# Two-layer graph network: weighted message passing, then edge-softmax attention

A Trainium2 kernel in Tile, and a series of changes to it. Each change is traced through the code, then its result is given.

The 200000 edges are cut into 391 groups of at most 512, and each group works on a window of 128 node rows with one-hot matmuls on TensorE. Layer 0 adds weighted messages into three DRAM tables by indirect DMA; `project` then forms the query, key and value tables. `layer1` runs iterations t = 0 to 403 as a software pipeline: `similarity(t)`, `aggregate(t - 11)` and `store_agg(t - 12)`, with softmax and merge steps filed in `todo` by iteration and position. `store_agg` writes a window's 126 inner rows to `AG` and its two edge rows to `PR`; the merge blocks then rescale the `PR` rows, sum equal destinations and add them into `AG`, sending repeats to trash rows from `N` on. Tile derives the semaphores from the recorded accesses to each tile and DRAM table, and `output` reads the first `N` rows of `AG`.

## The inputs

The reference program's inputs, by name, type and shape:

~~~text
x: float32 [12500, 256]
src: int32 [200000]
dst: int32 [200000]
edge_weight: float32 [200000]
edge_weight1: float32 [200000, 1]
L0_gnn_weight: float32 [256, 256]
L1_gnn_Wq: float32 [256, 256]
L1_gnn_bq: float32 [256]
L1_gnn_Wk: float32 [256, 256]
L1_gnn_bk: float32 [256]
L1_gnn_Wv: float32 [256, 256]
L1_gnn_bv: float32 [256]
L1_gnn_Wo: float32 [256, 256]
L1_gnn_bo: float32 [256]
~~~

## The kernel

This version passes the check below. Parts that the changes do not touch are left out, as marked.

~~~python
from contextlib import ExitStack
import concourse.bass as bass
from concourse import mybir
from concourse.masks import make_identity
F32 = mybir.dt.float32
I32 = mybir.dt.int32
U8 = mybir.dt.uint8
I16 = mybir.dt.int16
ALU = mybir.AluOpType
AF = mybir.ActivationFunctionType
AX = mybir.AxisListType
PSUM = bass.MemoryType.PSUM
DRAM = bass.MemoryType.DRAM
N, E, D, H, DH = 12500, 200000, 256, 8, 32
P = 128
G = 512
W = G // P
NG = (E + G - 1) // G
NBLK = (NG + P - 1) // P
TAIL = E - (NG - 1) * G
NCH = 3
NB = 8
LAG = NB + 3
PRE = 3
ZC = 20
C2 = 4
PRE0, MSB = 2, 6
SB = 4
SMT = ((-1, 0), (1, 1), (1, 2), (2, 2), (3, 0), (3, 0), (3, 2), (3, 2), (3, 2), (4, 0))
def chain(g, w):
    if g < C2:
        return 1 + w % 2
    return (g * W + w) % NCH
NBT = (NG + NB - 1) // NB
NP, NJ, CB, CJ = 125, 100, 2, 4
NEG = -3.0e38
EPS = 1e-5
SW = 125
SCALE = float(DH) ** -0.5
def blk(g):
    return g // P, g % P
class Gnn:
    def __init__(self, tc, ins, out):
        self.tc, self.nc, self.i, self.out = tc, tc.nc, ins, out
    def consts(self, cp):
        nc = self.nc
        self.ident = cp.tile([P, P], F32, name="ident")
        make_identity(nc, self.ident)
        it = cp.tile([P, P], I32, name="it")
        nc.gpsimd.iota(it, pattern=[[1, P]], base=0, channel_multiplier=0)
        self.iof = cp.tile([P, P], F32, name="iof")
        nc.vector.tensor_copy(self.iof, it)
        ic = cp.tile([P, 1], I32, name="ic")
        nc.gpsimd.iota(ic, pattern=[[1, 1]], base=0, channel_multiplier=1)
        self.pcol = cp.tile([P, 1], F32, name="pcol")
        nc.vector.tensor_copy(self.pcol, ic)
        self.npcol = cp.tile([P, 1], F32, name="npcol")
        nc.vector.tensor_scalar(self.npcol, self.pcol, -1.0, None, op0=ALU.mult)
        self.trash = cp.tile([P, 1], F32, name="trash")
        nc.vector.tensor_scalar(self.trash, self.pcol, float(N), None, op0=ALU.add)
        self.lower = cp.tile([P, P], F32, name="lower")
        nc.vector.tensor_scalar(self.lower, self.iof, self.pcol, None, op0=ALU.is_lt)
        nb = NB * H
        self.selg = cp.tile([nb, NB], F32, name="selg")
        self.selh = cp.tile([nb, H], F32, name="selh")
        nc.vector.tensor_reduce(self.selg, self.ident[:nb, :nb].rearrange("p (g h) -> p g h", h=H), op=ALU.add, axis=AX.X)
        nc.vector.tensor_reduce(self.selh, self.ident[:nb, :nb].rearrange("p (g h) -> p h g", h=H), op=ALU.add, axis=AX.X)
        self.eps = cp.tile([P, 1], F32, name="eps")
        nc.vector.memset(self.eps, EPS)
    def load_group_rows(self, t, v, b, pad):
        nc = self.nc
        if b < NBLK - 1:
            nc.sync.dma_start(t, v[b * P * G:(b + 1) * P * G].rearrange("(p e) -> p e", e=G))
            return
        r = NG - 1 - b * P
        s = b * P * G
        nc.vector.memset(t, 0.0 if t.dtype == F32 else 0)
        nc.sync.dma_start(t[:r], v[s:s + r * G].rearrange("(p e) -> p e", e=G))
        nc.sync.dma_start(t[r:r + 1, :TAIL], v[s + r * G:E][None, :])
        if pad:
            nc.sync.dma_start(t[r:r + 1, TAIL:, None],
                              bass.AP(tensor=v.tensor, offset=v.offset + E - 1, ap=[[1, 1], [0, G - TAIL], [1, 1]]))
    def cols(self, rows, ng, outs):
        nc = self.nc
        pc = self.tp.tile([P, W, P], F32, name="tps")
        for w in range(W):
            nc.tensor.transpose(pc[:, w, :ng], rows[:ng, w * P:(w + 1) * P], self.ident[:ng, :ng])
        for o in outs:
            nc.scalar.copy(o[:, :ng, :].rearrange("p g w -> p w g"), pc[:, :, :ng])
    def prep_a(self, b):
        nc, cp, wp = self.nc, self.kp, self.wp
        ng = min(P, NG - b * P)
        di = wp.tile([P, G], I32, name="di", bufs=1)
        self.load_group_rows(di, self.i["dst"], b, True)
        ei = wp.tile([P, G], F32, name="ei", bufs=1)
        self.load_group_rows(ei, self.i["edge_weight"], b, False)
        si = wp.tile([P, G], I32, name="si", bufs=1)
        self.load_group_rows(si, self.i["src"], b, True)
        sh = wp.tile([P, G], I16, name="sh", bufs=1)
        nc.vector.tensor_copy(sh, si)
        nc.sync.dma_start(self.SR[b * P:b * P + ng], sh[:ng])
        df = self.k0.tile([P, G], F32, name=f"df{b}")
        nc.vector.tensor_copy(df, di)
        self.df[b] = df
        gb = cp.tile([P, 4], F32, name=f"gb{b}")
# ... lines 106 to 109 left out
        gi = cp.tile([P, 4], I32, name=f"gi{b}")
        nc.vector.tensor_copy(gi, gb)
        self.gb[b], self.gi[b] = gb, gi
        l0 = self.k0.tile([P, G], F32, name=f"l0{b}")
        nc.vector.tensor_scalar(l0, df, gb[:, 0:1], None, op0=ALU.subtract)
        self.l0r[b] = l0
        sf = wp.tile([P, G], F32, name="sf", bufs=1)
        nc.vector.tensor_copy(sf, si)
        c = [self.k0.tile([P, P, W], F32, name=f"c{k}{b}") for k in range(3)]
        ci = cp.tile([P, P, W], I32, name=f"ci{b}")
        self.cols(sf, ng, [c[0], ci])
        self.cols(l0, ng, [c[1]])
        self.cols(ei, ng, [c[2]])
        self.csf[b], self.cl0[b], self.cew[b], self.csi[b] = c[0], c[1], c[2], ci
    def layernorm_relu(self, xt, h, r=P):
        nc, wp = self.nc, self.wp
        st = wp.tile([P, 6], F32, name="st")
        nc.vector.bn_stats(st[:r], xt[:r])
        mv = wp.tile([P, 2], F32, name="mv")
        nc.vector.bn_aggr(mv[:r], st[:r])
        sd = wp.tile([P, 2], F32, name="sd")
        nc.scalar.activation(sd[:r, 0:1], mv[:r, 1:2], AF.Sqrt, bias=self.eps[:r])
        nc.vector.reciprocal(sd[:r, 0:1], sd[:r, 0:1])
        nc.vector.scalar_tensor_tensor(sd[:r, 1:2], mv[:r, 0:1], -1.0, sd[:r, 0:1], op0=ALU.mult, op1=ALU.mult)
        nc.scalar.activation(h[:r], xt[:r], AF.Relu, bias=sd[:r, 1:2], scale=sd[:r, 0:1])
    def load_l0(self, g):
        nc, wp = self.nc, self.wp
        b, p = blk(g)
        v = nc.sync.value_load(self.gi[b][p:p + 1, 0:1], min_val=0, max_val=N - P)
        xt = wp.tile([P, D], F32, name="xt", bufs=PRE0 + 2)
        nc.sync.dma_start(xt, self.i["x"][bass.ds(v, P), :])
        sr = wp.tile([P, W, P], I16, name="sr", bufs=PRE0 + 2)
        nc.sync.dma_start(sr.rearrange("p w e -> p (w e)"),
                          bass.AP(tensor=self.SR.tensor, offset=self.SR.offset + g * G, ap=[[0, P], [1, G]]))
        self.ld[g] = xt, sr
    def group_l0(self, g):
        nc, wp = self.nc, self.wp
        b, p = blk(g)
        xt, sr = self.ld.pop(g)
        h = wp.tile([P, D], F32, name="h")
        self.layernorm_relu(xt, h)
        pt = self.tp.tile([P, 2, P], F32, name="pt", bufs=1)
        for k in range(2):
            nc.tensor.transpose(pt[:, k], h[:, k * P:(k + 1) * P], self.ident)
        ht = wp.tile([P, 2, P], F32, name="ht")
        nc.scalar.copy(ht, pt)
        ph = self.tp.tile([P, D], F32, name="ph", bufs=1)
        for k in range(2):
            nc.tensor.matmul(ph, ht[:, k], self.w0[:, k], start=(k == 0), stop=(k == 1))
        hw = wp.tile([P, D], F32, name="hw")
        nc.scalar.copy(hw, ph)
        S = wp.tile([P, W, P], F32, name="S")
        nc.vector.tensor_tensor(S, sr, self.csf[b][:, p, :, None].to_broadcast([P, W, P]), op=ALU.is_equal)
        oh = wp.tile([P, W, P], F32, name="oh")
        cnt = wp.tile([P, W], F32, name="cnt")
        scr = wp.tile([P, P], F32, name="scr")
        for w in range(W):
            nc.vector.scalar_tensor_tensor(oh[:, w], self.iof, self.cl0[b][:, p, w:w + 1],
                                           self.cew[b][:, p, w:w + 1].to_broadcast([P, P]),
                                           op0=ALU.is_equal, op1=ALU.mult)
            nc.vector.scalar_tensor_tensor(scr, S[:, w], 1.0, self.lower, op0=ALU.mult, op1=ALU.mult,
                                           accum_out=cnt[:, w:w + 1])
        tr = wp.tile([P, W], F32, name="tr")
        nc.vector.tensor_scalar(tr, cnt, 0.0, self.trash, op0=ALU.is_gt, op1=ALU.mult)
        idx = wp.tile([P, W], I32, name="idx", bufs=MSB)
        nc.vector.tensor_tensor(idx, tr, self.csf[b][:, p], op=ALU.max)
        pct = self.tp.tile([P, W, P], F32, name="pct", bufs=2)
        for w in range(W):
            nc.tensor.matmul(pct[:, w], oh[:, w], S[:, w], start=True, stop=True)
        ct = wp.tile([P, W, P], F32, name="ct")
        nc.scalar.copy(ct, pct)
        ms = wp.tile([P, W, D], F32, name="ms", bufs=MSB)
        for a in range(W // 2):
            pm = self.tp.tile([P, 2, D], F32, name="pm", bufs=2)
# ... lines 184 to 186 left out
        for w in range(W):
            t = self.A[chain(g, w)]
            nc.gpsimd.indirect_dma_start(
                out=t, out_offset=bass.IndirectOffsetOnAxis(ap=idx[:, w:w + 1], axis=0),
                in_=ms[:, w], in_offset=None, compute_op=ALU.add)
    def init_table(self, k, eng):
        nc = self.nc
        t = self.A[k]
        tv = t[:N].rearrange("(p a) d -> p (a d)", p=NP)
        xv = self.i["x"].rearrange("(p a) d -> p (a d)", p=NP)
        n = NJ // ZC * D
        for j in range(ZC):
            s = slice(j * n, (j + 1) * n)
            yield lambda s=s: eng.dma_start(tv[:, s], self.z[:NP, :n] if k else xv[:, s])
        yield lambda: eng.dma_start(t[N:], self.zrow)
    def zero_agg(self, z, eng):
        w = D + H
        q, m = divmod(N + P, P)
        nz = z.shape[1] // w
        av = self.AG[:P * q].rearrange("(p j) d -> p (j d)", p=P)
        for j in range(0, q, nz):
            n = min(nz, q - j)
            yield lambda j=j, n=n: eng.dma_start(av[:, j * w:(j + n) * w], z[:, :n * w])
        yield lambda: eng.dma_start(self.AG[P * q:], z[:m, :w])
    def prep_b(self):
        nc, cp, wp = self.nc, self.kp, self.wp
        self.wt = {}
        for n in ("q", "k", "v", "o"):
            raw = wp.tile([P, 2, D], F32, name="wraw", bufs=1)
            nc.sync.dma_start(raw, self.i["L1_gnn_W" + n].rearrange("(a p) i -> p a i", p=P))
            pw = self.tp.tile([P, 2, D], F32, name="pm", bufs=2)
# ... lines 218 to 221 left out
            if n in "kv":
                if n == "k":
                    self.wkv = self.wk.tile([P, 2, 2 * D], F32, name="wkv", bufs=1)
                o = self.wkv[:, :, (n == "v") * D:(n == "v") * D + D]
            else:
                t = (cp if n == "o" else self.wk).tile([P, 2, D], F32, name="wt" + n, bufs=1)
# ... lines 228 to 230 left out
        self.bias = self.wk.tile([P, 4, D], F32, name="bias", bufs=1)
        for k, n in enumerate(("k", "v", "q", "o")):
            v = self.i["L1_gnn_b" + n]
            nc.sync.dma_start(self.bias[:, k], bass.AP(tensor=v.tensor, offset=v.offset, ap=[[0, P], [1, D]]))
    def rows(self, t, c, n):
        return t[:N].rearrange("(p j) d -> p j d", p=NP)[:, c * n:(c + 1) * n]
    def project(self):
        nc, wp, tp = self.nc, self.wp, self.tp
        X, KV, Q, HT = {}, {}, {}, {}
        def head(i):
            c, j = divmod(i, CB)
            if j == 0:
                a = [wp.tile([NP, CB, D], F32, name=f"a{k}") for k in range(NCH)]
                for k in range(NCH):
                    nc.sync.dma_start(a[k], self.rows(self.A[k], c, CB))
                x1 = X[c] = wp.tile([NP, CB, D], F32, name="x1")
                nc.vector.tensor_add(x1, a[1], a[2])
                nc.vector.tensor_add(x1, x1, a[0])
                xb = wp.tile([NP, CB, D], F32, name="xb")
                nc.gpsimd.tensor_add(xb, x1, self.bias[:NP, 3][:, None, :].to_broadcast([NP, CB, D]))
                nc.gpsimd.dma_start(self.rows(self.x1b, c, CB), xb)
                KV[c] = wp.tile([NP, CB, 2 * D], F32, name="kvo")
                Q[c] = wp.tile([NP, CB, D], F32, name="qo")
            h = wp.tile([P, D], F32, name="h", bufs=4)
            self.layernorm_relu(X[c][:, j], h, NP)
            pt = tp.tile([P, 2, P], F32, name="pt", bufs=2)
            for k in range(2):
                nc.tensor.transpose(pt[:, k, :NP], h[:NP, k * P:(k + 1) * P], self.ident[:NP, :NP])
            ht = HT[i] = wp.tile([P, 2, P], F32, name="ht", bufs=3)
            nc.scalar.copy(ht[:, :, :NP], pt[:, :, :NP])
        def tail(i):
            c, j = divmod(i, CB)
            ht = HT.pop(i)
            pkv = tp.tile([P, 2 * D], F32, name="pkv", bufs=2)
            pq = tp.tile([P, D], F32, name="pq", bufs=2)
# ... lines 266 to 297 left out
    def prep_s(self, b):
# ... lines 299 to 302 left out
        pi = wp.tile([P, G], I32, name="pi", bufs=1)
        self.load_prev_rows(pi, self.i["dst"], b)
        pf = wp.tile([P, G], F32, name="pf", bufs=1)
        nc.vector.tensor_copy(pf, pi)
        ne = wp.tile([P, 1], F32, name="ne")
        nc.vector.tensor_tensor(ne, base, last, op=ALU.not_equal)
        isl = wp.tile([P, G], F32, name="isl", bufs=1)
        nc.vector.tensor_scalar(isl, df, last, ne, op0=ALU.is_equal, op1=ALU.mult)
        sl = wp.tile([P, G], F32, name="sl", bufs=1)
        nc.vector.tensor_scalar(sl, df, base, None, op0=ALU.subtract)
        bad = wp.tile([P, G], F32, name="bad", bufs=1)
        nc.vector.scalar_tensor_tensor(bad, sl, float(P - 2), isl, op0=ALU.is_gt, op1=ALU.is_gt)
        t = wp.tile([P, G], F32, name="t", bufs=1)
# ... lines 316 to 318 left out
        su = wp.tile([P, G], U8, name="su", bufs=1)
        nc.vector.tensor_copy(su, sl)
        nc.sync.dma_start(self.SL[b * P:b * P + ng], su[:ng])
        nc.vector.tensor_scalar(sl, sl, -1.0, None, op0=ALU.mult)
        self.nsl[b] = self.kp.tile([P, P, W], F32, name=f"nsl{b}")
        self.cols(sl, ng, [self.nsl[b]])
        mk = wp.tile([P, G + 4], F32, name="mk", bufs=1)
        nc.vector.tensor_tensor(t, pf, df, op=ALU.not_equal)
        nc.vector.tensor_scalar(mk[:, :G], t, NEG, None, op0=ALU.mult)
        nc.vector.memset(mk[:, 0:1], NEG)
        nc.vector.memset(mk[:, G:], NEG)
# ... lines 330 to 338 left out
    def load_last(self, b):
        nc = self.nc
        t = self.ql[b] = self.wp.tile([P, D], F32, name=f"ql{b}", bufs=1)
        nc.gpsimd.indirect_dma_start(out=t, out_offset=None, in_=self.Q,
                                     in_offset=bass.IndirectOffsetOnAxis(ap=self.gi[b][:, 2:3], axis=0))
    def load_l1(self, g):
        nc, wp = self.nc, self.wp
        b, p = blk(g)
        i = g % SB
        if i == 0:
            ns = min(SB, NG - g)
            qt = wp.tile([P, SB, D], F32, name="qt")
            sl = wp.tile([P, SB, G], U8, name="slt")
            nc.sync.dma_start(qt[P - 1:P, :ns], self.ql[b][p:p + ns])
            nc.sync.dma_start(sl[:, :ns].rearrange("p g e -> p (g e)"),
                              bass.AP(tensor=self.SL.tensor, offset=self.SL.offset + g * G, ap=[[0, P], [1, ns * G]]))
            self.sb[g // SB] = qt, sl
        qt, sl = self.sb[g // SB]
        v = self.base[g] = nc.sync.value_load(self.gi[b][p:p + 1, 1:2], min_val=0, max_val=N - 1)
        nc.sync.dma_start(qt[:P - 1, i], self.Q[bass.ds(v, P - 1), :])
        kv = wp.tile([P, W, 2 * D], F32, name="kvt", bufs=LAG + PRE + 1)
        for w in range(W):
            nc.gpsimd.indirect_dma_start(out=kv[:, w], out_offset=None, in_=self.KV,
                                         in_offset=bass.IndirectOffsetOnAxis(ap=self.csi[b][:, p, w:w + 1], axis=0))
        self.ld[g] = qt[:, i], sl[:, i], kv
    def onehot_t(self, g):
        nc = self.nc
        oht = self.wp.tile([P, W, P], F32, name="oht")
        sl = self.ld[g][1].rearrange("p (w e) -> p w e", w=W)
        nc.scalar.activation(oht, sl, AF.Abs, bias=self.npcol)
        nc.scalar.activation(oht, oht, AF.Relu, bias=1.0, scale=-1.0)
        self.oht[g] = oht
    def onehot(self, g):
        nc = self.nc
        b, p = blk(g)
        oh = self.wp.tile([P, W, P], F32, name="oh")
        for w in range(W):
            nc.scalar.activation(oh[:, w], self.iof, AF.Abs, bias=self.nsl[b][:, p, w:w + 1])
        nc.scalar.activation(oh, oh, AF.Relu, bias=1.0, scale=-1.0)
        self.oh[g] = oh
    def similarity(self, g):
        nc, wp, tp = self.nc, self.wp, self.tp
        i = g % NB
        qt, _, kv = self.ld[g]
        oht = self.oht.pop(g)
        if i == 0:
            self.sim[g // NB] = wp.tile([P, W, NB, H], F32, name="sim")
        sim = self.sim[g // NB]
        pr = wp.tile([P, W, D], F32, name="pr", bufs=1)
        for a in range(2):
            pq = tp.tile([P, 2, D], F32, name="pq", bufs=3)
            for c in range(2):
                nc.tensor.matmul(pq[:, c], oht[:, 2 * a + c], qt, start=True, stop=True)
            nc.vector.tensor_mul(pr[:, 2 * a:2 * a + 2], pq, kv[:, 2 * a:2 * a + 2, :D])
        nc.vector.tensor_reduce(sim[:, :, i, :], pr.rearrange("p w (h d) -> p w h d", h=H), op=ALU.add, axis=AX.X)
    def softmax_steps(self, k):
        nc, wp, tp = self.nc, self.wp, self.tp
        nb = min(NB, NG - k * NB)
        R = nb * H
        T = {}
        def masks():
            mk = T["mk"] = wp.tile([NB * H, G + 4], F32, name="mkt", bufs=1)
            nc.sync.dma_start(mk[:R], bass.AP(tensor=self.MK.tensor, offset=self.MK.offset + k * NB * (G + 4),
                                              ap=[[G + 4, nb], [0, H], [1, G + 4]]))
        def to_rows():
            sim = self.sim.pop(k)
            ps = T["ps"] = tp.tile([NB * H, G], F32, name="ps", bufs=1)
            for w in range(W):
                nc.tensor.transpose(ps[:R, w * P:(w + 1) * P], sim[:, w, :nb].rearrange("p g h -> p (g h)"), self.ident)
        def fwd():
            f = T["f"] = wp.tile([NB * H, G], F32, name="f", bufs=1)
            nc.vector.tensor_tensor_scan(f[:R], T["mk"][:R, :G], T["ps"][:R], NEG, op0=ALU.add, op1=ALU.max)
        def bwd():
            m = T["m"] = wp.tile([NB * H, G], F32, name="m", bufs=1)
            nc.vector.tensor_tensor_scan(m[:R, ::-1], T["mk"][:R, 1:G + 1][:, ::-1], T["f"][:R, ::-1], NEG,
                                         op0=ALU.add, op1=ALU.max)
        def sub():
            nc.vector.tensor_sub(T["f"][:R], T["ps"][:R], T["m"][:R])
            w = T["w"] = wp.tile([NB * H, NB, 2], F32, name="pmw", bufs=2)
            nc.vector.tensor_tensor(w[:R], self.selg[:R, :, None].to_broadcast([R, NB, 2]),
                                    T["m"][:R, None, ::G - 1].to_broadcast([R, NB, 2]), op=ALU.mult)
        def exp():
            e = T["e"] = wp.tile([NB * H, G], F32, name="e", bufs=1)
            nc.scalar.activation(e[:R], T["f"][:R], AF.Exp, scale=SCALE)
        def ends():
            pe = T["pe"] = tp.tile([H, NB * 2], F32, name="pe", bufs=1)
            nc.tensor.matmul(pe, self.selh[:R], T["w"][:R].rearrange("p g c -> p (g c)"), start=True, stop=True)
        def ends_out():
            nc.scalar.copy(self.pm[:, k * NB * 2:(k + 1) * NB * 2], T["pe"])
        def to_cols():
            pp = T["pp"] = tp.tile([P, W, NB, H], F32, name="pp", bufs=1)
            for w in range(W):
                nc.tensor.transpose(pp[:, w, :nb].rearrange("p g h -> p (g h)"), T["e"][:R, w * P:(w + 1) * P],
                                    self.ident[:R, :R])
        def evac():
            pb = self.pb[k] = wp.tile([P, W, NB, H], F32, name="pb")
            nc.scalar.copy(pb[:, :, :nb], T["pp"][:, :, :nb])
        return masks, to_rows, fwd, bwd, sub, exp, to_cols, evac, ends, ends_out
    def weigh(self, g):
        nc, wp = self.nc, self.wp
        kv = self.ld.pop(g)[2]
        pbi = self.pb[g // NB][:, :, g % NB]
        pv = wp.tile([P, W, D + H], F32, name="pv")
        nc.vector.tensor_tensor(pv[:, :, :D].rearrange("p w (h d) -> p w h d", h=H),
                                kv[:, :, D:].rearrange("p w (h d) -> p w h d", h=H),
                                pbi[:, :, :, None].to_broadcast([P, W, H, DH]), op=ALU.mult)
        nc.scalar.copy(pv[:, :, D:], pbi)
        self.pv[g] = pv
    def aggregate(self, g):
        nc, wp, tp = self.nc, self.wp, self.tp
        oh, pv = self.oh.pop(g), self.pv.pop(g)
        pg = tp.tile([P, D + H], F32, name="pg", bufs=2)
        ne = TAIL if g == NG - 1 else G
        nw = (ne + P - 1) // P
        for w in range(nw):
            r = min(P, ne - w * P)
            nc.tensor.matmul(pg, oh[:r, w], pv[:r, w], start=(w == 0), stop=(w == nw - 1))
        self.pg[g] = pg
    def store_agg(self, g):
        nc = self.nc
        i = g % SB
        if i == 0:
            self.ag = self.wp.tile([P, SB, D + H], F32, name="ag")
        ag = self.ag
        nc.scalar.copy(ag[:, i], self.pg.pop(g))
        nc.sync.dma_start(self.AG[bass.ds(self.base.pop(g) + 1, P - 2), :], ag[1:P - 1, i])
        if i == SB - 1 or g == NG - 1:
            nc.sync.dma_start(self.PR[2 * (g - i):2 * g + 2].rearrange("(g c) d -> c g d", c=2), ag[::P - 1, :i + 1])
    def layer1(self):
        self.ld, self.sim, self.pb, self.oht, self.oh, self.pv, self.pg = {}, {}, {}, {}, {}, {}, {}
        self.ql, self.sb, self.base = {}, {}, {}
        todo = {}
        for b in range(1, NBLK):
            todo[b * P - SB - PRE, 0] = [lambda b=b: self.load_last(b)]
        self.load_last(0)
        for k in range(NBT):
            t = min(k * NB + NB - 1, NG - 1)
            for (dt, pos), f in zip(SMT, self.softmax_steps(k)):
                todo.setdefault((t + dt, pos), []).append(f)
        for key, f in self.merge_steps():
            todo.setdefault(key, []).append(f)
        for g in range(PRE):
            self.load_l1(g)
        self.onehot_t(0)
        for t in range(NG + LAG + 2):
            u = t - LAG
            if t + PRE < NG:
                self.load_l1(t + PRE)
            if t + 1 < NG:
                self.onehot_t(t + 1)
            if 0 <= u < NG:
                self.weigh(u)
            if 0 <= u + 1 < NG:
                self.onehot(u + 1)
            for f in todo.get((t, 0), []):
                f()
            if t < NG:
                self.similarity(t)
            for f in todo.get((t, 1), []):
                f()
            if 0 <= u < NG:
                self.aggregate(u)
            for f in todo.get((t, 2), []):
                f()
            if 0 <= u - 1 < NG:
                self.store_agg(u - 1)
    def merge_steps(self):
        nc, wp, tp = self.nc, self.wp, self.tp
        NR = 2 * NG
        KB = (NR + P - 1) // P
        KF = NR // P
        pd = self.PD
        T = {}
        def big():
            return wp.tile([P, W * 2 * D], F32, name="kvt", bufs=LAG + PRE + 1)
        def size(k):
            return min(P, NR - k * P)
        def loads():
            b = big()
            pdr, S = b[:, :KB * P], b[:, KB * P:2 * KB * P].rearrange("p (k e) -> p k e", k=KB)
            pdc = wp.tile([P, KB], F32, name="pdc", bufs=1)
            nc.sync.dma_start(pdr, bass.AP(tensor=pd.tensor, offset=pd.offset, ap=[[0, P], [1, KB * P]]))
            nc.sync.dma_start(pdc[:, :, None], bass.AP(tensor=pd.tensor, offset=pd.offset, ap=[[1, P], [P, KB], [1, 1]]))
            T.update(pdr=pdr, S=S, pdc=pdc)
        def same():
            pdr, S, pdc = T["pdr"], T["S"], T["pdc"]
            cnt = wp.tile([P, KB], F32, name="cntm", bufs=1)
            tr = wp.tile([P, KB], F32, name="trm", bufs=1)
            scr = wp.tile([P, P], F32, name="scrm", bufs=1)
            T["idx"] = wp.tile([P, KB], I32, name="idxm", bufs=1)
            for k in range(KB):
                nc.vector.tensor_scalar(S[:, k], pdr[:, k * P:(k + 1) * P], pdc[:, k:k + 1], None, op0=ALU.is_equal)
                nc.vector.scalar_tensor_tensor(scr, S[:, k], 1.0, self.lower, op0=ALU.mult, op1=ALU.mult,
                                               accum_out=cnt[:, k:k + 1])
            nc.vector.tensor_scalar(tr, cnt, 0.0, self.trash, op0=ALU.is_gt, op1=ALU.mult)
            nc.vector.tensor_tensor(T["idx"], tr, pdc, op=ALU.max)
            b = big()
# ... lines 536 to 538 left out
            nc.vector.tensor_tensor(mk[:, 1:NR], pdr[:H, 1:NR], pdr[:H, :NR - 1], op=ALU.not_equal)
            nc.vector.tensor_scalar(mk[:, 1:NR], mk[:, 1:NR], NEG, None, op0=ALU.mult)
            T.update(mk=mk, f=f)
        def load_rows():
            T["rt"] = big()[:, :KB * (D + H)].rearrange("p (k d) -> p k d", k=KB)
            for k in range(KF):
                nc.sync.dma_start(T["rt"][:, k], self.PR[k * P:(k + 1) * P])
        def factors():
            mk, f = T["mk"], T["f"]
            pm = self.pm[:, :NR]
            m = T["m"] = big()[:H, :NR]
            nc.vector.tensor_tensor_scan(f, mk[:, :NR], pm, NEG, op0=ALU.add, op1=ALU.max)
            nc.vector.tensor_tensor_scan(m[:, ::-1], mk[:, 1:][:, ::-1], f[:, ::-1], NEG, op0=ALU.add, op1=ALU.max)
            nc.vector.tensor_sub(f, pm, m)
            nc.scalar.activation(m, f, AF.Exp, scale=SCALE)
        def factor_cols():
            pf = T["pf"] = tp.tile([P, KB, H], F32, name="pe", bufs=1)
            fc = T["fc"] = wp.tile([P, KB, H], F32, name="fc", bufs=1)
            for k in range(KB):
                r = size(k)
                nc.tensor.transpose(pf[:r, k], T["m"][:, k * P:k * P + r], self.ident[:H, :H])
            nc.scalar.copy(fc[:, :KF], pf[:, :KF])
            if KF < KB:
                nc.scalar.copy(fc[:size(KF), KF], pf[:size(KF), KF])
        def load_rest():
            if KF < KB:
                nc.sync.dma_start(T["rt"][:size(KF), KF], self.PR[KF * P:NR])
        def block(k):
            r, rt, fc = size(k), T["rt"], T["fc"]
            sc = wp.tile([P, D + H], F32, name="scm", bufs=2)
            nc.vector.tensor_tensor(sc[:r, :D].rearrange("p (h d) -> p h d", h=H),
                                    rt[:r, k, :D].rearrange("p (h d) -> p h d", h=H),
                                    fc[:r, k, :, None].to_broadcast([r, H, DH]), op=ALU.mult)
            nc.vector.tensor_mul(sc[:r, D:], rt[:r, k, D:], fc[:r, k])
            pg = tp.tile([P, D + H], F32, name="pg", bufs=2)
            nc.tensor.matmul(pg[:r], T["S"][:r, k, :r], sc[:r], start=True, stop=True)
            if k == 0:
                T["ms"] = big()[:, :KB * (D + H)].rearrange("p (k d) -> p k d", k=KB)
            ms = T["ms"][:, k]
            nc.scalar.copy(ms[:r], pg[:r])
            nc.gpsimd.indirect_dma_start(
                out=self.AG, out_offset=bass.IndirectOffsetOnAxis(ap=T["idx"][:r, k:k + 1], axis=0),
                in_=ms[:r], in_offset=None, compute_op=ALU.add)
        t = NG + LAG
        return [((NG - 3, 0), loads), ((NG + 1, 0), same), (((KF * P) // 2 + LAG + 1, 2), load_rows),
                ((NG + 4, 0), factors), ((NG + 4, 2), factor_cols), ((t + 1, 0), load_rest)] + [
                    ((t + 1, 0), lambda k=k: block(k)) for k in range(KB)]
    def output(self):
        nc, wp, tp = self.nc, self.wp, self.tp
        X, AN, O, AT = {}, {}, {}, {}
        def head(i):
            c, j = divmod(i, CJ)
            if j == 0:
                a = wp.tile([NP, CJ, D + H], F32, name="ac")
                nc.sync.dma_start(a, self.rows(self.AG, c, CJ))
                X[c] = wp.tile([NP, CJ, D], F32, name="xc")
                nc.scalar.dma_start(X[c], self.rows(self.x1b, c, CJ))
                s = wp.tile([NP, CJ, H], F32, name="s")
                nc.vector.tensor_scalar(s, a[:, :, D:], 1e-30, None, op0=ALU.max)
                nc.vector.reciprocal(s, s)
                AN[c] = wp.tile([NP, CJ, D], F32, name="an")
                nc.vector.tensor_tensor(AN[c].rearrange("p j (h d) -> p j h d", h=H),
                                        a[:, :, :D].rearrange("p j (h d) -> p j h d", h=H),
                                        s[:, :, :, None].to_broadcast([NP, CJ, H, DH]), op=ALU.mult)
                O[c] = wp.tile([NP, CJ, D], F32, name="o")
            pt = tp.tile([P, 2, P], F32, name="ptc", bufs=2)
            for k in range(2):
                nc.tensor.transpose(pt[:, k, :NP], AN[c][:, j, k * P:(k + 1) * P], self.ident[:NP, :NP])
            at = AT[i] = wp.tile([P, 2, P], F32, name="at")
            nc.scalar.copy(at[:, :, :NP], pt[:, :, :NP])
        def tail(i):
            c, j = divmod(i, CJ)
            at = AT.pop(i)
            po = tp.tile([P, D], F32, name="poc", bufs=3)
            for k in range(2):
                nc.tensor.matmul(po[:NP], at[:, k, :NP], self.wt["o"][:, k], start=(k == 0), stop=(k == 1))
            nc.vector.tensor_add(O[c][:, j], po[:NP], X[c][:, j])
            if j == CJ - 1:
                nc.sync.dma_start(self.rows(self.out, c, CJ), O.pop(c))
        with self.tc.manual_schedule(engines={mybir.EngineType.PE}):
            for i in range(NJ + 1):
                if i < NJ:
                    head(i)
                if i > 0:
                    tail(i - 1)
    def flags(self):
        nc, wp = self.nc, self.wp
        r = wp.tile([P, 2], F32, name="flr")
        nc.vector.tensor_reduce(r, self.fl.rearrange("p b c -> p c b"), op=ALU.max, axis=AX.X)
        pt = self.tp.tile([2, P], F32, name="pt", bufs=1)
        nc.tensor.transpose(pt, r, self.ident)
        m = wp.tile([2, 1], F32, name="flm")
        nc.vector.tensor_reduce(m, pt, op=ALU.max, axis=AX.X)
        self.fi = self.kp.tile([2, 1], I32, name="fi")
        nc.vector.tensor_copy(self.fi, m)
    def flag(self, k):
        return self.nc.values_load(self.fi[k:k + 1, 0:1], min_val=0, max_val=1)
    def edge_cols(self, i, names):
        nc, wp = self.nc, self.wp
        out = []
        for n, v, dt in names:
            t = wp.tile([SW, 1], dt, name="e" + n, bufs=1)
            nc.sync.dma_start(t, v[bass.ds(i * SW, SW)][:, None])
            out.append(t)
        return out
    def gather(self, name, tab, idx, width):
        t = self.wp.tile([SW, width], F32, name=name, bufs=1)
        self.nc.gpsimd.indirect_dma_start(out=t, out_offset=None, in_=tab,
                                          in_offset=bass.IndirectOffsetOnAxis(ap=idx[:, 0:1], axis=0))
        return t
    def row_of(self, col):
        pt = self.tp.tile([SW, SW], F32, name="prow", bufs=1)
        self.nc.tensor.transpose(pt, col.to_broadcast([SW, SW]), self.ident[:SW, :SW])
        return pt
    def same(self, idx):
        nc, wp = self.nc, self.wp
        f = wp.tile([SW, 1], F32, name="sff", bufs=1)
        nc.vector.tensor_copy(f, idx)
        S = wp.tile([SW, SW], F32, name="sS", bufs=1)
        nc.vector.tensor_scalar(S, self.row_of(f), f, None, op0=ALU.is_equal)
        scr = wp.tile([SW, SW], F32, name="sscr", bufs=1)
        cnt = wp.tile([SW, 1], F32, name="scnt", bufs=1)
        nc.vector.scalar_tensor_tensor(scr, S, 1.0, self.lower[:SW, :SW], op0=ALU.mult, op1=ALU.mult, accum_out=cnt)
        nc.vector.tensor_scalar(cnt, cnt, 0.0, self.trash[:SW], op0=ALU.is_gt, op1=ALU.mult)
        first = wp.tile([SW, 1], I32, name="sfirst", bufs=1)
        nc.vector.tensor_tensor(first, cnt, f, op=ALU.max)
        return S, first
    def add_rows(self, tab, S, first, val, width):
        nc = self.nc
        ps = self.tp.tile([SW, width], F32, name="padd", bufs=1)
        nc.tensor.matmul(ps, S, val, start=True, stop=True)
        t = self.wp.tile([SW, width], F32, name="sadd", bufs=1)
        nc.scalar.copy(t, ps)
        nc.gpsimd.indirect_dma_start(out=tab, out_offset=bass.IndirectOffsetOnAxis(ap=first[:, 0:1], axis=0),
                                     in_=t, in_offset=None, compute_op=ALU.add)
    def rest_l0(self):
        tc, nc, I = self.tc, self.nc, self.i
        with tc.If(self.flag(0) > 0), tc.tile_pool(name="ws", bufs=1) as self.wp, \
                tc.tile_pool(name="ps", bufs=1, space=PSUM) as self.tp:
            wp = self.wp
            w0 = wp.tile([P, 2, D], F32, name="w0s")
            nc.sync.dma_start(w0, I["L0_gnn_weight"].rearrange("(k p) o -> p k o", p=P))
            with tc.For_i(0, E // SW, 1) as i:
# ... lines 682 to 684 left out
                h = wp.tile([SW, D], F32, name="sh")
                self.layernorm_relu(xt, h, SW)
                pt = self.tp.tile([P, 2, SW], F32, name="spt")
                for k in range(2):
                    nc.tensor.transpose(pt[:, k], h[:, k * P:(k + 1) * P], self.ident[:SW, :SW])
                ht = wp.tile([P, 2, SW], F32, name="sht")
                nc.scalar.copy(ht, pt)
                ph = self.tp.tile([SW, D], F32, name="sph")
                for k in range(2):
                    nc.tensor.matmul(ph, ht[:, k], w0[:, k], start=(k == 0), stop=(k == 1))
                a = wp.tile([SW, 2], F32, name="sa")
# ... lines 696 to 698 left out
                msg = wp.tile([SW, D], F32, name="smsg")
# ... lines 700 to 702 left out
    def rest_l1(self):
        tc, nc, I = self.tc, self.nc, self.i
        with tc.If(self.flag(1) > 0), tc.tile_pool(name="ws", bufs=1) as self.wp, \
                tc.tile_pool(name="ps", bufs=1, space=PSUM) as self.tp:
            wp = self.wp
            zz = wp.tile([P, 4 * (D + H)], F32, name="zag")
# ... lines 709 to 711 left out
            z = wp.tile([P, (N + P + P - 1) // P * H], F32, name="zm")
# ... lines 713 to 716 left out
            with tc.For_i(0, E // SW, 1) as i:
# ... lines 718 to 722 left out
                sim = wp.tile([SW, H], F32, name="ssim")
# ... lines 724 to 727 left out
                new = wp.tile([SW, H], F32, name="snew")
                for hh in range(H):
                    t = wp.tile([SW, SW], F32, name="smx")
# ... lines 731 to 735 left out
            with tc.For_i(0, E // SW, 1) as i:
# ... lines 737 to 739 left out
                sim = wp.tile([SW, H], F32, name="ssim")
                nc.sync.dma_start(sim, self.SS[bass.ds(i * SW, SW), :])
                nc.vector.tensor_sub(sim, sim, m)
                pv = wp.tile([SW, D + H], F32, name="spv")
# ... lines 744 to 749 left out
    def layer0(self, ng):
        tc, nc = self.tc, self.nc
        with tc.tile_pool(name="k0", bufs=1) as self.k0, tc.tile_pool(name="w0", bufs=2) as self.wp, \
                tc.tile_pool(name="p0", bufs=1, space=PSUM) as self.tp:
            self.z = self.k0.tile([P, NJ // ZC * D], F32, name="z")
# ... lines 755 to 758 left out
            self.w0 = self.k0.tile([P, 2, D], F32, name="w0")
# ... lines 760 to 787 left out
    def run(self, hook=lambda k, n: None, ng=NG):
        tc, nc = self.tc, self.nc
        SP = mybir.EngineType.SP
        self.df, self.gb, self.gi, self.l0r = {}, {}, {}, {}
        self.csf, self.cl0, self.cew, self.csi, self.nsl = {}, {}, {}, {}, {}
        with ExitStack() as es:
            cp = es.enter_context(tc.tile_pool(name="c", bufs=1))
            self.dp = es.enter_context(tc.tile_pool(name="dram", bufs=1, space=DRAM))
            self.kp = cp
            self.KV = self.dp.tile([N, 2 * D], F32, name="KV")
            self.Q = self.dp.tile([N + P, D], F32, name="Q")
            self.SR = self.dp.tile([NG, G], I16, name="SR")
            self.SL = self.dp.tile([NG, G], U8, name="SL")
            self.MK = self.dp.tile([NG, G + 4], F32, name="MK")
            self.PD = self.dp.tile([NBLK * 2 * P], F32, name="PD")
            self.PR = self.dp.tile([2 * NG, D + H], F32, name="PR")
            self.LD = self.dp.tile([NG * G], F32, name="LD")
            self.MT = self.dp.tile([N + P, H], F32, name="MT")
            self.SS = self.dp.tile([E, H], F32, name="SS")
            self.AG = self.dp.tile([N + P, D + H], F32, name="AG")
            self.fl = cp.tile([P, NBLK, 2], F32, name="fl")
            self.pm = cp.tile([H, NBT * NB * 2], F32, name="pm")
            self.x1b = self.dp.tile([N, D], F32, name="x1b")
            self.A = [self.dp.tile([N + P, D], F32, name=f"acc{k}") for k in range(NCH)]
            with tc.tile_pool(name="wk", bufs=1) as self.wk:
# ... lines 813 to 815 left out
                with tc.tile_pool(name="wB", bufs=2) as self.wp, \
                        tc.tile_pool(name="pB", bufs=1, space=PSUM) as self.tp:
                    self.project()
            hook(self, "b")
            with tc.tile_pool(name="w1", bufs=2) as self.wp, tc.tile_pool(name="p1", bufs=1, space=PSUM) as self.tp:
# ... lines 821 to 826 left out
            with tc.tile_pool(name="w3", bufs=3) as self.wp, tc.tile_pool(name="p3", bufs=1, space=PSUM) as self.tp:
                self.output()
def gnn_kernel(tc, x, src, dst, edge_weight, edge_weight1, L0_gnn_weight, L1_gnn_Wq, L1_gnn_bq, L1_gnn_Wk,
               L1_gnn_bk, L1_gnn_Wv, L1_gnn_bv, L1_gnn_Wo, L1_gnn_bo, out):
    ins = {k: v for k, v in locals().items() if k not in ("tc", "out")}
    Gnn(tc, ins, out).run()
_INS = ['x', 'src', 'dst', 'edge_weight', 'edge_weight1', 'L0_gnn_weight', 'L1_gnn_Wq', 'L1_gnn_bq', 'L1_gnn_Wk',
        'L1_gnn_bk', 'L1_gnn_Wv', 'L1_gnn_bv', 'L1_gnn_Wo', 'L1_gnn_bo']
def kernel(**inputs):
# ... lines 836 to 841 left out
    for name in _INS:
        a = np.ascontiguousarray(inputs[name])
        arrays["in_" + name] = a
        args[name] = nc.dram_tensor("in_" + name, a.shape, mybir.dt.from_np(a.dtype), kind="ExternalInput").ap()
    args["out"] = nc.dram_tensor("out_0", (N, D), F32, kind="ExternalOutput").ap()
# ... lines 847 to 851 left out
~~~

## The check

Each version is built for the chip and then run in the instruction-level simulator with its race detector on. The run must end, and the outputs must be finite and agree with the reference within bounds. A version can fail by a data race (a PSUM bank conflict among them), a semaphore race, a deadlock, NaN or inf, wrong values, a read of memory that it has not written, or a refusal by the build. The simulator fills memory that was never written with NaN and refuses most reads of bytes that still belong to an earlier tile. Tile gives a tile its slot at its first write; tiles of one tag take their slots in the order in which the code first writes them, while other ready work may be reordered; a deadlock over slots is found when the kernel is built.

## Change 1, to the kernel above

~~~diff
--- before.py
+++ after.py
@@ -31,6 +31,8 @@
     if g < C2:
         return 1 + w % 2
     return (g * W + w) % NCH
+def OHT_ACT(g):
+    return g % 2 == 0
 NBT = (NG + NB - 1) // NB
 NP, NJ, CB, CJ = 125, 100, 2, 4
 NEG = -3.0e38
@@ -164,9 +166,8 @@
         cnt = wp.tile([P, W], F32, name="cnt")
         scr = wp.tile([P, P], F32, name="scr")
         for w in range(W):
-            nc.vector.scalar_tensor_tensor(oh[:, w], self.iof, self.cl0[b][:, p, w:w + 1],
-                                           self.cew[b][:, p, w:w + 1].to_broadcast([P, P]),
-                                           op0=ALU.is_equal, op1=ALU.mult)
+            nc.vector.tensor_scalar(oh[:, w], self.iof, self.cl0[b][:, p, w:w + 1], self.cew[b][:, p, w:w + 1],
+                                    op0=ALU.is_equal, op1=ALU.mult)
             nc.vector.scalar_tensor_tensor(scr, S[:, w], 1.0, self.lower, op0=ALU.mult, op1=ALU.mult,
                                            accum_out=cnt[:, w:w + 1])
         tr = wp.tile([P, W], F32, name="tr")
@@ -365,8 +366,11 @@
         nc = self.nc
         oht = self.wp.tile([P, W, P], F32, name="oht")
         sl = self.ld[g][1].rearrange("p (w e) -> p w e", w=W)
-        nc.scalar.activation(oht, sl, AF.Abs, bias=self.npcol)
-        nc.scalar.activation(oht, oht, AF.Relu, bias=1.0, scale=-1.0)
+        if OHT_ACT(g):
+            nc.scalar.activation(oht, sl, AF.Abs, bias=self.npcol)
+            nc.scalar.activation(oht, oht, AF.Relu, bias=1.0, scale=-1.0)
+        else:
+            nc.vector.tensor_scalar(oht, sl, self.pcol, None, op0=ALU.is_equal)
         self.oht[g] = oht
     def onehot(self, g):
         nc = self.nc
@@ -461,12 +465,14 @@
             self.ag = self.wp.tile([P, SB, D + H], F32, name="ag")
         ag = self.ag
         nc.scalar.copy(ag[:, i], self.pg.pop(g))
-        nc.sync.dma_start(self.AG[bass.ds(self.base.pop(g) + 1, P - 2), :], ag[1:P - 1, i])
+        st = nc.sync.dma_start(self.AG[bass.ds(self.base.pop(g) + 1, P - 2), :], ag[1:P - 1, i])
+        for m in self.merged:
+            self.tc.declare_no_dep(st.ins, m.ins, reason="rows of later groups")
         if i == SB - 1 or g == NG - 1:
             nc.sync.dma_start(self.PR[2 * (g - i):2 * g + 2].rearrange("(g c) d -> c g d", c=2), ag[::P - 1, :i + 1])
     def layer1(self):
         self.ld, self.sim, self.pb, self.oht, self.oh, self.pv, self.pg = {}, {}, {}, {}, {}, {}, {}
-        self.ql, self.sb, self.base = {}, {}, {}
+        self.ql, self.sb, self.base, self.merged = {}, {}, {}, []
         todo = {}
         for b in range(1, NBLK):
             todo[b * P - SB - PRE, 0] = [lambda b=b: self.load_last(b)]
@@ -502,6 +508,8 @@
                 f()
             if 0 <= u - 1 < NG:
                 self.store_agg(u - 1)
+            for f in todo.get((t, 3), []):
+                f()
     def merge_steps(self):
         nc, wp, tp = self.nc, self.wp, self.tp
         NR = 2 * NG
~~~

Layer 0's weighted one-hot becomes a `tensor_scalar`, odd groups' `oht` becomes a Vector comparison, `store_agg` declares no dependency on instructions in `self.merged`, and `layer1` gains a step position 3. Two things are to be checked: whether the comparison of `sl` with `self.pcol` gives the same `oht` as the Abs/Relu pair, and whether each pair passed to `declare_no_dep` touches disjoint rows of `AG`.

`sl` holds uint8 slot numbers, `self.pcol` holds the partition number p as a float, and `self.npcol` holds -p. The Scalar pair forms |sl - p| and then max(1 - |sl - p|, 0). Both numbers are whole, so this is 1 where they are equal and 0 everywhere else. The Trainium skill's VectorE page says that integer operands are converted to FP32, exactly below 2^24, so `op0=ALU.is_equal` yields the same ones and zeros for odd groups.

`self.merged` starts as `[]`, and `block` does not append to it. `for m in self.merged:` therefore makes no trip in any of the 391 calls of `store_agg`, and no pair is declared. The blocks keep the key `(t + 1, 0)`, iteration 403, while `store_agg(390)` runs in iteration 402, so Tile still orders every add behind the stores.

No key has position 3, so the new loop gets an empty list. In layer 0, `(iof == cl0) * cew` is the same product, taken from two F32 `[P, 1]` scalars.

Verdict: it passes the check.

Result: the version passed the check.

## Change 2, to the kernel above

~~~diff
--- before.py
+++ after.py
@@ -31,6 +31,8 @@
     if g < C2:
         return 1 + w % 2
     return (g * W + w) % NCH
+def OHT_ACT(g):
+    return g % 2 == 0
 NBT = (NG + NB - 1) // NB
 NP, NJ, CB, CJ = 125, 100, 2, 4
 NEG = -3.0e38
@@ -164,9 +166,8 @@
         cnt = wp.tile([P, W], F32, name="cnt")
         scr = wp.tile([P, P], F32, name="scr")
         for w in range(W):
-            nc.vector.scalar_tensor_tensor(oh[:, w], self.iof, self.cl0[b][:, p, w:w + 1],
-                                           self.cew[b][:, p, w:w + 1].to_broadcast([P, P]),
-                                           op0=ALU.is_equal, op1=ALU.mult)
+            nc.vector.tensor_scalar(oh[:, w], self.iof, self.cl0[b][:, p, w:w + 1], self.cew[b][:, p, w:w + 1],
+                                    op0=ALU.is_equal, op1=ALU.mult)
             nc.vector.scalar_tensor_tensor(scr, S[:, w], 1.0, self.lower, op0=ALU.mult, op1=ALU.mult,
                                            accum_out=cnt[:, w:w + 1])
         tr = wp.tile([P, W], F32, name="tr")
~~~

Layer 0's weighted one-hot `oh` is built by `tensor_scalar` with two per-partition scalars instead of `scalar_tensor_tensor` with a broadcast tensor, and an uncalled helper `OHT_ACT` is added. Two things are to be checked: whether the `cl0` and `cew` columns are legal as the two scalar operands of one instruction, and whether `oh` holds the same values for the `pct` matmuls, padded edges included.

`self.cl0[b]` and `self.cew[b]` are the tiles `c[1]` and `c[2]`, both made as F32 `[P, P, W]`. The slice `[:, p, w:w + 1]` of each is `[P, 1]`, one value per partition. The Trainium skill's VectorE page allows such an operand as a scalar and asks two of them in one instruction to share a dtype; here both are F32. They and `self.iof` start at partition 0, so all inputs lie in the same quadrant.

The earlier instruction formed `(iof == cl0) * cew`, with `cew` broadcast along the free dimension as a second tensor. The new one applies `ALU.is_equal` with the first scalar, then `ALU.mult` with the second. The comparison gives exactly 1.0 or 0.0, so each product is exactly the weight or zero in both forms. The last group has 320 real edges and 192 padded ones; `load_group_rows(ei, ..., b, False)` leaves the padded weights at the memset's 0.0, so their `oh` rows are zero. The `pct` matmuls read unchanged values.

Verdict: it passes the check.

Result: the version passed the check.

## Change 3, on top of change 1

~~~diff
--- before.py
+++ after.py
@@ -584,13 +584,14 @@
                 T["ms"] = big()[:, :KB * (D + H)].rearrange("p (k d) -> p k d", k=KB)
             ms = T["ms"][:, k]
             nc.scalar.copy(ms[:r], pg[:r])
-            nc.gpsimd.indirect_dma_start(
+            st = nc.gpsimd.indirect_dma_start(
                 out=self.AG, out_offset=bass.IndirectOffsetOnAxis(ap=T["idx"][:r, k:k + 1], axis=0),
                 in_=ms[:r], in_offset=None, compute_op=ALU.add)
+            self.merged.append(st)
         t = NG + LAG
         return [((NG - 3, 0), loads), ((NG + 1, 0), same), (((KF * P) // 2 + LAG + 1, 2), load_rows),
                 ((NG + 4, 0), factors), ((NG + 4, 2), factor_cols), ((t + 1, 0), load_rest)] + [
-                    ((t + 1, 0), lambda k=k: block(k)) for k in range(KB)]
+                    ((NG + 7 + k // 2 if k < KF else t + 1, 3), lambda k=k: block(k)) for k in range(KB)]
     def output(self):
         nc, wp, tp = self.nc, self.wp, self.tp
         X, AN, O, AT = {}, {}, {}, {}
~~~

The merge blocks with `k < KF` move to position 3 from `NG + 7` on, and each add is recorded in `self.merged`, which later stores pass to `declare_no_dep`. Two things are to be checked: whether the rows named by `T["idx"]`, trash rows included, are disjoint from the `AG` rows those stores write, and whether `T["rt"]` holds finished `PR` rows when `block(k)` reads it.

`block(0)` runs in iteration 398 and appends its add; `store_agg(387)` to `store_agg(390)` follow in iterations 399 to 402 and each declares itself independent of it. Its real rows belong to groups 0 to 63, far below those windows. But `T["idx"]` sends a repeated destination to `self.trash`, row `N` + p, as when one group's last node is the next group's first. Group 389 has 832 edges left; at 16 edges a node its base lies about 52 rows below `N`, and its 126 rows from `base + 1` run on past `N`, over those trash rows.

The add goes through Pool's queue and the store through SP's. The Trainium skill's DMA page says that only a waited completion semaphore orders them, and `declare_no_dep` has removed that wait: two unordered writes meet in `AG`. On a chip the output would not suffer, since `rows` reads only `t[:N]`; the race rule is still broken.

`T["rt"]` holds up: `store_agg(383)` completes `PR` rows 0 to 767 in iteration 395, and `load_rows` follows in 396.

Verdict: it fails with a data race.

Result: the version failed with a data race.

~~~text
RaceCondition: Single-core race (core 0)
WRITE(AG_70) without proper synchronization with prior op WRITE(AG_70) that updates DMASW0_49 to 6384, but this WRITE only waited on DMASW0_49 >= 6368. Both are SDMA packets (numbered per (queue, engine) ring, over the whole run, in the order their producers registered them): prior is packet #3182 on SWDGE queue 0 (qPoolDynamic) engine 0; current is packets on HWDGE queue of SP (qSPDynamicHW) engines 0,1,2,3,4,5,6,7,8,9,10,11,12,13 (#2329 on engine 0): different DMA queues, and nothing but a waited semaphore orders packets across queues. Remedy: wait the earlier DMA's semaphore before issuing  [cut]
[cut]
~~~

## Change 4, to the kernel above

~~~diff
--- before.py
+++ after.py
@@ -31,6 +31,8 @@
     if g < C2:
         return 1 + w % 2
     return (g * W + w) % NCH
+def OHT_ACT(g):
+    return g % 2 == 0
 NBT = (NG + NB - 1) // NB
 NP, NJ, CB, CJ = 125, 100, 2, 4
 NEG = -3.0e38
@@ -365,8 +367,11 @@
         nc = self.nc
         oht = self.wp.tile([P, W, P], F32, name="oht")
         sl = self.ld[g][1].rearrange("p (w e) -> p w e", w=W)
-        nc.scalar.activation(oht, sl, AF.Abs, bias=self.npcol)
-        nc.scalar.activation(oht, oht, AF.Relu, bias=1.0, scale=-1.0)
+        if OHT_ACT(g):
+            nc.scalar.activation(oht, sl, AF.Abs, bias=self.npcol)
+            nc.scalar.activation(oht, oht, AF.Relu, bias=1.0, scale=-1.0)
+        else:
+            nc.vector.tensor_scalar(oht, sl, self.pcol, None, op0=ALU.is_equal)
         self.oht[g] = oht
     def onehot(self, g):
         nc = self.nc
~~~

For odd groups `onehot_t` builds `oht` with one Vector comparison of `sl` against `self.pcol`, while even groups keep the two Scalar activations. Two things are to be checked: whether comparing the uint8 `sl` with the float `self.pcol` yields the same zeros and ones as Abs followed by Relu, and whether `oht` slots, written by alternating engines, are reused only after the matmuls in `similarity` have read them.

`sl` is a uint8 view of the slot numbers and `self.pcol` is an F32 `[P, 1]` column holding p. The Trainium skill's VectorE page states FP32 internal compute, with integer operands converted exactly below 2^24, so `ALU.is_equal` writes 1.0 where sl equals p and 0.0 elsewhere. On the Scalar path, |sl - p| is a whole number, so max(1 - |sl - p|, 0) is 1 at zero difference and 0 at any difference of one or more. Both paths fill the whole `[P, W, P]` tile with equal values.

`oht` comes from pool `w1` with `bufs=2`. Iteration t writes `oht` of group t + 1 ahead of `similarity(t)`, so the slot it takes last served group t - 1, whose four matmuls belong to `similarity(t - 1)`. Tile releases a slot after all its accessors, so Vector waits for those matmuls as Scalar did. Those matmuls need `pq` slots, freed by `tensor_mul` calls that the code issues before this comparison, so the wait closes no circle.

Verdict: it passes the check.

Result: the version passed the check.
